# A change to a kernel

A Trainium2 kernel in raw Bass. Each change is traced through the code before it is run; then its result is given, and at the end why.

## The inputs

The reference program's inputs, by name, type and shape:

~~~text
L0_attn_x_bld: float32 [2, 1024, 128]
L0_attn_Wq: float32 [128, 16, 64]
L0_attn_Wkv_down: float32 [128, 32]
L0_attn_Wk_up: float32 [32, 16, 64]
L0_attn_Wv_up: float32 [32, 16, 64]
L0_attn_Wout: float32 [16, 64, 128]
L0_ffn_base_W: float32 [128, 128]
L0_ffn_base_b: float32 [128]
L0_ffn_shared_A: float32 [16, 128]
L0_ffn_shared_B: float32 [128, 16]
L0_ffn_routed_A: float32 [6, 16, 128]
L0_ffn_routed_B: float32 [6, 128, 16]
L0_ffn_router_W: float32 [6, 128]
L0_ffn_router_b: float32 [6]
L0_c: float32 [2, 128]
L0_wmod: float32 [128, 768]
L1_attn_in_proj_w: float32 [384, 128]
L1_attn_in_proj_b: float32 [384]
L1_attn_out_w: float32 [128, 128]
L1_attn_out_b: float32 [128]
L1_ffn_norm_w: float32 [128]
L1_ffn_w_macro: float32 [4, 128]
L1_ffn_w_micro: float32 [4, 2, 128]
L1_ffn_w1: float32 [8, 256, 128]
L1_ffn_w2: float32 [8, 128, 256]
L1_c: float32 [2, 128]
L1_wmod: float32 [128, 768]
~~~

## The kernel

This version passes the check below. Parts that the changes do not touch are left out, as marked.

~~~python
from contextlib import ExitStack
import numpy as np
import concourse.bass as bass
from concourse import mybir
F32 = mybir.dt.float32
F16 = mybir.dt.float16
BF16 = mybir.dt.bfloat16
ALU = mybir.AluOpType
ACT = mybir.ActivationFunctionType
AX = mybir.AxisListType
P = 128
B, L, D = 2, 1024, 128
T = B * L
NT = T // P
CH = 512
NC = T // CH
# ... lines 17 to 20 left out
NH, HD1, WIN, SHIFT = 8, 16, 64, 32
NGR, E1, F1 = 4, 8, 256
UP = 64.0
# ... lines 24 to 66 left out
UNITS = 2 * NC * E1
# ... lines 68 to 78 left out
def program(nc, a, out):
    with ExitStack() as ctx:
        def sb(name, shape, dt=F32):
            return ctx.enter_context(nc.sbuf_tensor(name, shape, dt))
        def sem(name):
            return ctx.enter_context(nc.semaphore(name))
        bank = [ctx.enter_context(nc.psum_tensor(f"bank{i}", [P, CH], F32)) for i in range(2)]
        stT = ctx.enter_context(nc.psum_tensor("stT", [P, 2, 2 * CH], F32))
        bankY = ctx.enter_context(nc.psum_tensor("bankY", [P, CH], F32))
        bankM = ctx.enter_context(nc.psum_tensor("bankM", [P, CH], F32))
# ... lines 89 to 107 left out
        NR = R0 * (E0 + 1)
# ... lines 109 to 119 left out
        head_of = sb("head_of", [P, NH])
        wv_eo = sb("wv_eo", [P, 2, NH // 2, 2 * HD1])
        bq_s = sb("bq_s", [P, 1])
        ga2 = sb("ga2", [P, B])
        ob_v = sb("ob_v", [P, 1])
# ... lines 125 to 131 stand in the diff
        wq_wo = sa("wq_wo", [P, H0, D])
        wk_wv = sa("wk_wv", [P, H0, C0])
        wqT, wo = wq_wo[0:HD0], wq_wo[HD0:P]
# ... lines 135 to 138 left out
        lat_hi = sa("lat_hi", [P, T], F16)
        lat = sa("lat", [97, T], F16)
        latO = sa("latO", [P, NT, C0])
        ones32 = sa("ones32", [P, C0])
        q_hi0 = sa("q_hi0", [P, NG // 2, L], F16)
        q_lo0 = sa("q_lo0", [P, NG // 2, L], F16)
        q_hi = [q_hi0[:], xc[:].bitcast(F16).rearrange("p (g t) -> p g t", t=L)]
        q_lo = [q_lo0[:], sq[:].bitcast(F16).rearrange("p (g t) -> p g t", t=L)]
        q_st = sa("q_st", [97, B * H0, L], F16)
# ... lines 148 to 153 left out
        neg_max = sa("neg_max", [GR * QB, P], F16)
# ... lines 155 to 166 left out
        wx = sb("wx", [P, NT, NR])
        wxT = sb("wxT", [NR, T])
        lowr = sb("lowr", [NR, 2, CH])
# ... lines 170 to 188 stand in the diff
            "c_loaded", "w_attn_loaded", "ident_step", "consts", "csil_step", "silu_ready", "mod_product",
            "gate_step", "x_turned", "xT_ready", "qk_product", "qk_ready", "vo_product", "vo_ready", "lat_product",
            "lat_hi", "lat_top", "lat_ready", "latO_product", "latO_ready", "q_product", "q_hi_ready", "q_lo_ready", "q_staged", "q_lo_later",
# ... lines 192 to 194 left out
        x_loaded = [sem(f"x_loaded{c}") for c in range(NC)]
        q_placed = [sem(f"q_placed{i}") for i in range(len(Q_LOTS))]
        N = {n: sem("n_" + n) for n in ("mean", "centred", "squared", "var", "ln", "rstd", "scaled", "h")}
        W = {n: sem("w_" + n) for n in (
            "small_loaded", "w12_loaded", "consts_b", "logits", "exp_in", "exp_out", "weights_ready",
            "wx_turned", "wxT_ready", "low_product", "low_ready", "ffn_product", "ffn_ready", "x_ffn",
            "prep", "bias_product", "k_product", "k_biased", "hwin_ready", "q_product", "v_product", "q_ready", "k_ready",
            "v_ready", "s_product", "max_ready",
            "sub_ready", "exp_ready", "p_turned", "pT_ready", "o_product", "inv_ready",
# ... lines 204 to 211 stand in the diff
        block = ctx.enter_context(nc.Block())
        def norm_count(k, name, v):
# ... lines 214 to 219 left out
        def need(eng, s, v):
            if not isinstance(v, int) or v > 0:
                eng.wait_ge(s, v)
        def windows(eng, body):
            def slot(j):
                body(j, lambda d: (j - d, (j - d) % 2) if 0 <= j - d < NT else None)
            for j in range(6):
                slot(j)
# ... lines 228 to 230 left out
            for j in range(NT, NT + LAST_STAGE):
                slot(j)
# ... lines 233 to 237 left out
        def need_low(eng, u):
            if u >= 0:
                eng.wait_ge(E["hid_lo_odd" if u % 2 else "hid_lo_even"], u // 2 + 1)
# ... lines 241 to 258 left out
        def _(sp):
            for c in range(NC):
                sp.dma_start(x_rows[:, 4 * c:4 * c + 4, :], x_dram[:, 4 * c:4 * c + 4, :]).then_inc(x_loaded[c], 16)
                if c == 0:
                    sp.dma_start(cT[:, 0, :], a["c0T"]).then_inc(S["c_loaded"], 16)
                    sp.dma_start(cT[:, 1, :], a["c1T"]).then_inc(S["c_loaded"], 16)
                if c == 1:
                    sp.dma_start(wmod[:, 0, :], a["wmod0"]).then_inc(S["c_loaded"], 16)
                    sp.dma_start(wmod[:, 1, :], a["wmod1"]).then_inc(S["c_loaded"], 16)
            sp.dma_start(wqT, a["wqT"]).then_inc(S["w_attn_loaded"], 16)
            sp.dma_start(wkT, a["wkT"]).then_inc(S["w_attn_loaded"], 16)
            sp.dma_start(wvT, a["wvT"]).then_inc(S["w_attn_loaded"], 16)
            sp.dma_start(wo, a["wo"]).then_inc(S["w_attn_loaded"], 16)
            for r in range(GR):
                sp.dma_start(wkv[:, r, :], a["wkv"]).then_inc(S["w_attn_loaded"], 16)
            for dst, name in ((bwT, "bwT"), (downT, "downT"), (up, "up"), (rw, "rw"), (bb, "bb"), (wqkv, "wqkv"),
                              (bqkv, "bqkv"), (owT, "owT"), (ob, "ob"), (nw, "nw"), (wrT, "wrT")):
                sp.dma_start(dst[:], a[name]).then_inc(W["small_loaded"], 16)
            sp.dma_start(rb[:], a["rb"].partition_broadcast(P)).then_inc(W["small_loaded"], 16)
            def place_queries(lot):
                g0, g1 = Q_LOTS[lot]
                sp.wait_ge(S["q_hi_ready"], 2 * g1)
                sp.wait_ge(*((S["q_lo_later"], 2 * g1 - 2) if lot else (S["q_lo_ready"], 2)))
                bq, g2, g3 = g0 // GR, g0 % GR, g0 % GR + g1 - g0
                for j in range(GR):
                    for row, src in ((0, q_hi), (C0, q_lo), (2 * C0, q_hi)):
                        sp.dma_start(q_st[row:row + C0, GR * g0 + j:GR * g1:GR, :],
                                     src[bq][C0 * j:C0 * j + C0, g2:g3, :]).then_inc(q_placed[lot], 16)
            place_queries(0)
            place_queries(1)
            for g in range(NG):
                sp.wait_ge(S["neg_max_ready"], g + 1)
                sp.dma_start(q_st[96:97, GR * g:GR * g + GR, :].rearrange("o j (i t) -> o (j i) t", t=P),
                             neg_max[:]).then_inc(S["max_placed"], 16)
# ... lines 293 to 300 stand in the diff
            sp.wait_ge(S["stored"], 16 * NC)
        @block.gpsimd
        def _(pool):
            pool.memset(identf[:], 0.0).then_inc(S["ident_step"], 1)
            pool.wait_ge(S["ident_step"], 1)
            pool.affine_select(out=identf[:], in_=identf[:], compare_op=ALU.not_equal, fill=1.0, base=0,
                               pattern=[[-1, P]], channel_multiplier=1).then_inc(S["ident_step"], 1)
# ... lines 308 to 313 left out
            pool.affine_select(out=identb[:], in_=identb[:], compare_op=ALU.not_equal, fill=1.0, base=0,
                               pattern=[[-1, P]], channel_multiplier=1).then_inc(S["consts"], 1)
            pool.affine_select(out=maskb[:], in_=maskb[:], compare_op=ALU.is_ge, fill=NEG, base=0,
                               pattern=[[-1, P]], channel_multiplier=1).then_inc(S["consts"], 1)
            pool.wait_ge(S["consts"], 4)
            pool.memset(lat[96:97, :], 1.0).then_inc(S["consts"], 1)
            pool.wait_ge(S["consts"], 5)
            pool.memset(ones32[:], 1.0).then_inc(S["consts"], 1)
# ... lines 322 to 344 stand in the diff
            wv = wqkv[:, 2 * D:3 * D].rearrange("p (n e k) -> p n e k", e=2, k=HD1)
            for e in range(2):
                pool.tensor_copy(wv_eo[:, e, :, e * HD1:(e + 1) * HD1], wv[:, :, e, :]).then_inc(W["pchain"], 1)
            def later_low(g, c):
                n, cs = 2 * g + c, slice(c * CH, (c + 1) * CH)
                pool.wait_ge(S["q_staged"], n - 1)
                pool.tensor_tensor(q_lo[g // GR][:, g % GR, cs], q_stage[n % 2], q_hi[g // GR][:, g % GR, cs],
                                   ALU.subtract).then_inc(S["q_lo_later"], 1)
            def normalise(g):
# ... lines 354 to 356 left out
                pool.tensor_tensor(y_n[:, g % 3, 1, :], y_raw[:, 1, :], ln_sum[:, 1, :], ALU.mult)\
                    .then_inc(S["y_n1_ready"], 1)
            def mask(t):
                for hs in (slice(0, 2), slice(2, 4)):
# ... lines 361 to 363 left out
                    pool.affine_select(out=tri, in_=tri, compare_op=ALU.is_ge, fill=0.0, base=0,
                                       pattern=[[0, 2], [1, P]], channel_multiplier=-1)\
# ... lines 366 to 377 left out
            for t in range(STEPS + 2):
# ... lines 379 to 383 left out
                if 0 <= pp < STEPS // 2:
                    add_pair(pp, slice(2 - 2 * (t % 2), 4 - 2 * (t % 2)))
# ... lines 386 to 392 stand in the diff
                if stage(2):
                    i, q = stage(2)
                    need(pool, W["v_product"], i - 1)
                    pool.sem_inc(S["pool_passed"], 1)
                    pool.tensor_copy(hwin[:, q, :], hT[:, bass.ds(i * P, P)]).then_inc(W["hwin_ready"], 1)
                if stage(0):
                    i, q = stage(0)
                    need(pool, W["s_product"], i - 1)
                    pool.sem_inc(S["pool_passed"], 1)
                    shape = [P, NH, WIN]
                    for w in range(2):
                        pool.tensor_tensor(kx[:, q, w],
                                           kT[:, bass.ds(i * P + w * WIN, WIN)].unsqueeze(1).broadcast_to(shape),
                                           head_of[:].unsqueeze(2).broadcast_to(shape), ALU.mult)\
                            .then_inc(W["k_ready"], 1)
            windows(pool, window)
            for u in range(1, UNITS, 2):
                pool.wait_ge(E["hid_hi"], u + 1)
                pool.tensor_tensor(hidh[:, u % HH, 1, :], hid[:, u % HB, :], hidh[:, u % HH, 0, :], ALU.subtract)\
                    .then_inc(E["hid_lo_odd"], 1)
        @block.tensor
        def _(pe):
            mm = pe.matmul
# ... lines 416 to 603 left out
            for i in range(NT):
                if i % 4 == 0:
                    pe.wait_ge(N["h"], norm_count(1, "h", i // 4 + 1))
                m = mm(bank[0][:, i * E0:(i + 1) * E0], hT[:, i * P:(i + 1) * P], rw[:], start=True, stop=True)
            m.then_inc(W["logits"], 1)
            lowb, outb = (bank[1], bankY), (bankM, bank[0])
            def low(c):
                if c >= 2:
                    pe.wait_ge(W["low_ready"], c - 1)
                mm(lowb[c % 2][0:NR, :], downT[:], hT[:, c * CH:(c + 1) * CH], start=True, stop=True)\
# ... lines 614 to 616 left out
            pe.wait_ge(W["weights_ready"], 1)
# ... lines 618 to 621 left out
            for c in range(NC):
                if c >= 2:
                    pe.wait_ge(W["ffn_ready"], c - 1)
                mm(outb[c % 2][:], bwT[:], hT[:, c * CH:(c + 1) * CH], start=True, stop=False)
                pe.wait_ge(W["low_ready"], c + 1)
                mm(outb[c % 2][:], up[:], lowr[:, c % 2, :], start=False, stop=True).then_inc(W["ffn_product"], 1)
# ... lines 628 to 634 stand in the diff
                pe.wait_ge(N["h"], norm_count(2, "h", (3, 3, h2_count, h2_count)[c]))
                need(pe, W["k_biased"], c - 1)
                mm((bankY, bankM)[c % 2][:], wqkv[:, D:2 * D], hT[:, c * CH:(c + 1) * CH], start=True, stop=True)\
                    .then_inc(W["k_product"], 1)
            def out_product(c):
# ... lines 640 to 642 left out
                mm(bank[c % 2][:], owT[:], oT[:, c * CH:(c + 1) * CH], start=True, stop=True)\
                    .then_inc(W["att_product"], 1)
            def window(j, stage):
                if stage(1):
# ... lines 647 to 649 left out
                    need(pe, W["sub_ready"], i - 1)
                    for w in range(2):
                        m = mm(quad[q][WIN * w:WIN * w + WIN, :], qw[:, q, WIN * w:WIN * w + WIN],
                               kx[:, q, w].rearrange("p h k -> p (h k)"), start=True, stop=True)
# ... lines 654 to 675 left out
                if stage(4):
# ... lines 677 to 681 left out
                    for w in range(2):
                        for r in range(NH // 2):
                            mm(o[32 * r:32 * r + 32, w * WIN:(w + 1) * WIN], vw[:, q, w, 32 * r:32 * r + 32],
                               pT[:, q, r * P + w * WIN:r * P + (w + 1) * WIN], start=True, stop=True)
                    for r in range(NH // 2):
                        m = mm(o[32 * r:32 * r + 32, P:2 * P], ones_eo[:], pT[:, q, r * P:(r + 1) * P],
# ... lines 688 to 697 left out
            def mean(c):
# ... lines 699 to 701 left out
                mm(quad[c % 2], mean_w[:], xT[:, c * CH:(c + 1) * CH], start=True, stop=True).then_inc(N["mean"], 1)
            def var(k, c):
                pe.wait_ge(N["squared"], norm_count(k, "squared", c + 1))
                if k < 5:
# ... lines 706 to 712 stand in the diff
                    to = bank[1][:]
# ... lines 714 to 720 stand in the diff
                m.then_inc(E["logits"], 1)
# ... lines 722 to 728 stand in the diff
            def turn_out(c):
                pe.wait_ge(x_final, c + 1)
                need(pe, S["out_rows"], c)
                for i in range(4):
                    m = pe.transpose(bankM[:, i * P:(i + 1) * P], xT[:, (4 * c + i) * P:(4 * c + i + 1) * P],
                                     identf[:])
                m.then_inc(S["out_turned"], 1)
            def first_product(u):
                q, e = u // E1, u % E1
                cs = slice(q % NC * CH, (q % NC + 1) * CH)
                if e == 0:
                    pe.wait_ge(E["xn_lo"], q + 1)
                need(pe, E["act"], u - 1)
                for f in range(2):
                    at = e * F1 + f * P
                    for t, (wp, xp) in enumerate(((0, 0), (0, 1), (1, 0))):
# ... lines 745 to 757 stand in the diff
                if e == 0:
                    need(pe, E["z"], q - 1)
                    if q in (3, 5):
                        pe.wait_ge(N["ln"], norm_count(5, "ln", q - 1))
                for n, (f, wp, hp) in enumerate([(f, *p) for f in range(2) for p in ((0, 0), (0, 1), (1, 0))]):
                    at = (2 * e + f) * P
                    m = mm(bank[q % 2][:], w2h[:, wp, at:at + P], hidh[:, u % HH, hp, f * CH:(f + 1) * CH],
                           start=(e == 0 and n == 0), stop=(e == E1 - 1 and n == 5))
# ... lines 766 to 774 left out
            logits(0, 0)
# ... lines 776 to 780 left out
            turn_weights(0, 1)
            pe.wait_ge(W["w_lo"], 2)
# ... lines 783 to 791 stand in the diff
                    var(5, 2 * h)
                    var(5, 2 * h + 1)
                if s == 4:
# ... lines 795 to 802 stand in the diff
                    turn_out(OUT_AT.index(u))
                second_product(u)
            turn_out(NC - 1)
        @block.scalar
        def _(act):
            A = nc.scalar.activation
            act.preload_act_table_set("natural_log_exp_and_others")
            act.wait_ge(S["c_loaded"], 64)
            A(csil[:, 0, :], cT[:].rearrange("p l b -> p (l b)"), ACT.Exp, scale=-1.0).then_inc(S["csil_step"], 1)
            for c in range(NC):
                act.wait_ge(S["x_turned"], c + 1)
                A(xT[:, c * CH:(c + 1) * CH], quad[c], ACT.Copy).then_inc(S["xT_ready"], 1)
            def norm(k, eps, centre):
                for i in range(NC + 1):
                    if i < NC:
                        cs = slice(i * CH, (i + 1) * CH)
                        act.wait_ge(N["centred"], norm_count(k, "centred", i + 1))
                        A(sq[:, cs], xc[:, cs], ACT.Square).then_inc(N["squared"], 1)
                    if i >= 1:
                        cs = slice((i - 1) * CH, i * CH)
                        act.wait_ge(N["var"], norm_count(k, "var", i))
                        A(rstd[:, cs], quad[2 + (i - 1) % 2], ACT.Ln, bias=epsc[:, eps:eps + 1]).then_inc(N["ln"], 1)
                        act.wait_ge(N["ln"], norm_count(k, "ln", i))
                        A(rstd[:, cs], rstd[:, cs], ACT.Exp, scale=-0.5).then_inc(N["rstd"], 1)
            norm(0, 0, True)
            act.wait_ge(S["qk_product"], 1)
            A(qk[:], bank[0][:], ACT.Copy, scale=HD0 ** -0.5).then_inc(S["qk_ready"], 1)
            def latents(c):
                act.wait_ge(S["lat_product"], c + 1)
                cs = slice(c * CH, (c + 1) * CH)
                A(lat_hi[:, cs], bank[c % 2][:], ACT.Copy).then_inc(S["lat_hi"], 1)
                A(lat[0:2 * C0, cs], bank[c % 2][0:2 * C0, :], ACT.Copy).then_inc(S["lat_top"], 1)
            def queries(g, c):
                n = 2 * g + c
                act.wait_ge(S["q_product"], n + 1)
                A(q_hi[g // GR][:, g % GR, c * CH:(c + 1) * CH], q_bank(n), ACT.Copy).then_inc(S["q_hi_ready"], 1)
                if n >= 2:
                    need(act, S["q_lo_later"], n - 3)
                    A(q_stage[n % 2], q_bank(n), ACT.Copy).then_inc(S["q_staged"], 1)
# ... lines 842 to 845 left out
            def exps(t, part):
# ... lines 847 to 853 left out
                for j in (2 * part, 2 * part + 1):
                    e = 4 * t + j
                    act.wait_ge(S["st_ready"], e + 1)
                    A(probs_of(t)[:, j, 0:width], bank[e % 2][:, 0:width], ACT.Exp).then_inc(S["exp_done"], 1)
            def move_y(g, c):
# ... lines 859 to 861 left out
                A(y_raw[:, c, :], bankY[:], ACT.Copy).then_inc(S["y_moved"], 1)
            def log_sum(g, c):
# ... lines 864 to 866 left out
                A(ln_sum[:, c, :], bankM[:], ACT.Ln).then_inc(S["ln_done"], 1)
            def inverse(g, c):
                act.wait_ge(S["ln_done"], 2 * g + c + 1)
                A(ln_sum[:, c, :], ln_sum[:, c, :], ACT.Exp, scale=-1.0).then_inc(S["inv_ready"], 1)
            def negate_max(g):
# ... lines 872 to 874 left out
                A(neg_max[:], quad[2][0:GR * QB, 0:P], ACT.Copy, scale=-1.0).then_inc(S["neg_max_ready"], 1)
# ... lines 876 to 896 left out
            norm(1, 0, True)
            act.wait_ge(W["exp_in"], 1)
# ... lines 899 to 905 stand in the diff
            outb = (bankM, bank[0])
            for c in range(NC):
# ... lines 908 to 910 left out
                A(ffn[:, c % 2, :], outb[c % 2][:], ACT.Identity, bias=bb[:]).then_inc(W["ffn_ready"], 1)
            norm(2, 0, True)
            act.wait_ge(W["prep"], 1)
            for c in range(NC):
                act.wait_ge(W["k_product"], c + 1)
                A(kT[:, c * CH:(c + 1) * CH], (bankY, bankM)[c % 2][:], ACT.Identity, bias=bqkv[:, 1:2])\
                    .then_inc(W["k_biased"], 1)
            def window(j, stage):
                if stage(2):
                    i, q = stage(2)
                    act.wait_ge(W["sub_ready"], i + 1)
                    need(act, W["p_turned"], i - 1)
                    A(pw[:, q], sub[:, q], ACT.Exp).then_inc(W["exp_ready"], 1)
# ... lines 924 to 929 left out
                if stage(3):
# ... lines 931 to 933 left out
                    A(pT[:, q], quad[2 + q][:], ACT.Copy).then_inc(W["pT_ready"], 1)
# ... lines 935 to 939 left out
            for c in range(NC):
# ... lines 941 to 943 left out
                A(ffn[:, c % 2, :], bank[c % 2][:], ACT.Identity, bias=ob_v[:]).then_inc(W["att_ready"], 1)
            def square(k, c):
# ... lines 946 to 951 left out
                cs = slice(c * CH, (c + 1) * CH)
                A(sq[:, cs], (xc if k == 3 else z)[:, cs], ACT.Square).then_inc(N["squared"], 1)
            def inv_root(k, c):
                cs = slice(c * CH, (c + 1) * CH)
                bank_v = quad[2 + c % 2] if k < 5 else (bankM, bank[1])[c % 2][:]
                act.wait_ge(N["var"], norm_count(k, "var", c + 1))
                A(rstd[:, cs], bank_v, ACT.Ln, bias=epsc[:, min(k, 4) - 3:min(k, 4) - 2]).then_inc(N["ln"], 1)
                act.wait_ge(N["ln"], norm_count(k, "ln", c + 1))
                A(rstd[:, cs], rstd[:, cs], ACT.Exp, scale=-0.5).then_inc(N["rstd"], 1)
            def xn_high(k, c):
                act.wait_ge(E["xn"], NC * k + c + 1)
                if k:
                    act.wait_ge(E["pre"], E1 * (c + 1))
                A(xnh[:, 0, c * CH:(c + 1) * CH], xc[:, c * CH:(c + 1) * CH], ACT.Copy).then_inc(E["xn_hi"], 1)
# ... lines 966 to 974 stand in the diff
                    .then_inc(S["out_rows"], 1)
            square(3, 0)
# ... lines 977 to 989 left out
            exp_logits(0, 0)
            square(4, 2)
# ... lines 992 to 1000 stand in the diff
                A(hid[:, u % HB, :], stT[:, u % 2, :], ACT.Silu, scale=1.0 / UP).then_inc(E["act"], 1)
            def hidden_high(u):
                act.wait_ge(E["hid_w"], u + 1)
                need(act, E["y"], u - HH + 1)
                A(hidh[:, u % HH, 0, :], hid[:, u % HB, :], ACT.Copy).then_inc(E["hid_hi"], 1)
            for u in range(UNITS + 2):
                k, h, s = next_half(u - AHEAD) if u < UNITS else (0, 0, -1)
# ... lines 1008 to 1015 left out
                    xn_high(k, 2 * h)
                    xn_high(k, 2 * h + 1)
# ... lines 1018 to 1024 stand in the diff
                    hidden_high(u - 2)
                if u < UNITS:
                    silu(u)
            rows_out(NC - 1)
        def add_ffn(dve, V, c):
            dve.wait_ge(W["ffn_ready"], c + 1)
            cs = slice(c * CH, (c + 1) * CH)
            V.scalar_tensor_tensor(out=xT[:, cs], in0=ffn[:, c % 2, :], scalar=mod[:, 0, 5, c // 2:c // 2 + 1],
                                   in1=xT[:, cs], op0=ALU.mult, op1=ALU.add).then_inc(W["x_ffn"], 1)
# ... lines 1034 to 1039 left out
        def _(dve):
# ... lines 1041 to 1052 left out
            def centre(k):
                for c in range(NC):
                    cs = slice(c * CH, (c + 1) * CH)
                    dve.wait_ge(N["mean"], norm_count(k, "mean", c + 1))
                    V.tensor_tensor(xc[:, cs], xT[:, cs], quad[c % 2], ALU.subtract).then_inc(N["centred"], 1)
# ... lines 1058 to 1069 left out
            def norm(k, l, sh, sc, shifted=False):
                if k:
                    centre(k)
                for c in range(NC):
# ... lines 1074 to 1076 left out
                    V.scalar_tensor_tensor(out=xc[:, cs], in0=xc[:, cs], scalar=mod[:, l, sc, b:b + 1],
                                           in1=rstd[:, cs], op0=ALU.mult, op1=ALU.mult).then_inc(N["scaled"], 1)
# ... lines 1079 to 1088 left out
            def queries(g, c):
# ... lines 1090 to 1092 left out
                V.tensor_tensor(q_lo[g // GR][:, g % GR, cs], q_bank(n), q_hi[g // GR][:, g % GR, cs],
                                ALU.subtract).then_inc(S["q_lo_ready"], 1)
# ... lines 1095 to 1099 left out
            V.tensor_copy(vo[:].rearrange("p g d -> p (g d)"), bankM[:]).then_inc(S["vo_ready"], 1)
            dve.wait_ge(S["latO_product"], 1)
            V.tensor_copy(latO[:], bankY[:].rearrange("p (n c) -> p n c", c=C0)).then_inc(S["latO_ready"], 1)
# ... lines 1103 to 1164 left out
            def top_two(x, w, tiny):
# ... lines 1166 to 1168 left out
                other = x.unsqueeze(2).broadcast_to([P, NT, n, n])
                own = x.unsqueeze(3).broadcast_to([P, NT, n, n])
                then(V.tensor_tensor(g, other, own, ALU.is_gt))
                then(V.tensor_tensor(q, other, own, ALU.is_equal))
                then(V.tensor_tensor(q, q, earlier[:, 0:n, 0:n].unsqueeze(1).broadcast_to([P, NT, n, n]), ALU.mult))
# ... lines 1174 to 1177 left out
                then(V.tensor_tensor(w, x, r, ALU.mult))
                s1 = st[:, 4, :, 0:1]
                then(V.tensor_reduce(s1, w.unsqueeze(2), AX.X, ALU.add))
                then(V.tensor_scalar(s1, s1, tiny, None, ALU.add))
                then(V.reciprocal(s1, s1))
                then(V.tensor_tensor(w, w, s1.broadcast_to([P, NT, n]), ALU.mult))
            norm(1, 0, 3, 4)
            dve.wait_ge(W["logits"], 1)
            l0 = lg[:, :, 0:E0]
            then(V.tensor_tensor(l0, bank[0][:, 0:NT * E0].rearrange("p (t e) -> p t e", e=E0),
                                 rb[:].unsqueeze(1).broadcast_to([P, NT, E0]), ALU.add))
# ... lines 1189 to 1195 stand in the diff
            V.tensor_copy(wx[:, :, R0:NR].rearrange("p t (e r) -> p t e r", r=R0),
                          wts[:, :, 0:E0].unsqueeze(3).broadcast_to([P, NT, E0, R0])).then_inc(W["weights_ready"], 1)
            lowb = (bank[1], bankY)
            for c in range(NC):
# ... lines 1200 to 1203 left out
                V.tensor_tensor(lowr[:, c % 2, :], lowb[c % 2][0:NR, :], wxT[:, c * CH:(c + 1) * CH], ALU.mult)\
# ... lines 1205 to 1208 left out
            then(V.tensor_scalar(bq_s[:], bqkv[:, 0:1], HD1 ** -0.5, None, ALU.mult))
            V.tensor_scalar(ga2[:], mod[:, 1, 2, :], 2.0, None, ALU.mult).then_inc(W["prep"], 1)
            norm(2, 1, 0, 1, shifted=True)
            dve.wait_ge(W["bias_product"], 1)
# ... lines 1213 to 1219 stand in the diff
                    i, q = stage(5)
                    dve.wait_ge(W["o_product"], i + 1)
                    o = (bankY, bankM)[q]
                    V.reciprocal(inv_w[:, q, :], o[:, P:2 * P]).then_inc(W["inv_ready"], 1)
                    dve.wait_ge(W["inv_ready"], i + 1)
                    V.tensor_tensor(oT[:, bass.ds(i * P, P)], o[:, 0:P], inv_w[:, q, :], ALU.mult)\
                        .then_inc(W["o_ready"], 1)
                if stage(1):
                    i, q = stage(1)
                    s4 = quad[q].rearrange("p (h k) -> p h k", h=NH)
# ... lines 1230 to 1232 left out
                    need(dve, W["exp_ready"], i - 1)
                    V.tensor_tensor(sub[:, q], s4, mx[:, q, :].unsqueeze(2).broadcast_to([P, NH, WIN]),
                                    ALU.subtract).then_inc(W["sub_ready"], 1)
            windows(dve, window)
            def add_attention(c):
                dve.wait_ge(W["att_ready"], c + 1)
                b = c // 2
                for to, at, m in shifted_pieces_back(c):
                    V.scalar_tensor_tensor(out=xT[:, to:to + m], in0=ffn[:, c % 2, at:at + m],
                                           scalar=ga2[:, b:b + 1], in1=xT[:, to:to + m], op0=ALU.mult,
                                           op1=ALU.add).then_inc(W["x_att"], 1)
            def centre_chunk(c):
                cs = slice(c * CH, (c + 1) * CH)
                dve.wait_ge(N["mean"], norm_count(3, "mean", c + 1))
                V.tensor_tensor(xc[:, cs], xT[:, cs], quad[c % 2], ALU.subtract).then_inc(N["centred"], 1)
            def modulate(c):
                cs, b = slice(c * CH, (c + 1) * CH), c // 2
                dve.wait_ge(N["rstd"], norm_count(3, "rstd", c + 1))
                V.scalar_tensor_tensor(out=xc[:, cs], in0=xc[:, cs], scalar=mod[:, 1, 4, b:b + 1],
                                       in1=rstd[:, cs], op0=ALU.mult, op1=ALU.mult).then_inc(N["scaled"], 1)
                dve.wait_ge(N["scaled"], norm_count(3, "scaled", c + 1))
                V.tensor_scalar(z[:, cs], xc[:, cs], mod[:, 1, 3, b:b + 1], None, ALU.add).then_inc(N["h"], 1)
            def rms(k, c):
                cs = slice(c * CH, (c + 1) * CH)
                dve.wait_ge(N["rstd"], norm_count(4 + k, "rstd", c + 1))
                V.scalar_tensor_tensor(out=xc[:, cs], in0=z[:, cs], scalar=nw[:], in1=rstd[:, cs],
                                       op0=ALU.mult, op1=ALU.mult).then_inc(E["xn"], 1)
            def xn_low(k, c):
# ... lines 1261 to 1273 stand in the diff
                    i.then_inc(W["dchain"], 1)
                dve.wait_ge(W["dchain"], chain2[0])
# ... lines 1276 to 1285 left out
            def route(k, h, step):
                if step == 0:
                    dve.wait_ge(E["logits"], 2 * k + h + 1)
                    both(V.tensor_copy(lgh, bankM[:, 0:HT * 12].rearrange("p (t e) -> p t e", e=12)))
                    lm, lu = lgh[:, :, 0:NGR], lgh[:, :, NGR:12].rearrange("p t (g e) -> p t g e", e=2)
                    both(V.tensor_reduce(stm, lm.unsqueeze(2), AX.X, ALU.max),
                         V.tensor_reduce(stu, lu, AX.X, ALU.max))
                    both(V.tensor_tensor(lm, lm, stm.broadcast_to([P, HT, NGR]), ALU.subtract))
                    V.tensor_tensor(lu, lu, stu.unsqueeze(3).broadcast_to([P, HT, NGR, 2]), ALU.subtract)\
                        .then_inc(E["exp_in"], 1)
                if step == 1:
                    dve.wait_ge(E["exp_out"], 2 * k + h + 1)
# ... lines 1298 to 1315 left out
                if step == 4:
# ... lines 1317 to 1320 left out
                    V.tensor_tensor(w4[:, :, :, 1], best, w4[:, :, :, 0], ALU.subtract)\
                        .then_inc(E["weights_ready"], 1)
            def add_mixed(q):
                cs = slice(q % NC * CH, (q % NC + 1) * CH)
                dve.wait_ge(E["y"], E1 * (q + 1))
                V.scalar_tensor_tensor(out=z[:, cs], in0=bank[q % 2][:], scalar=1.0 / UP, in1=z[:, cs],
                                       op0=ALU.mult, op1=ALU.add).then_inc(E["z"], 1)
            def final(c):
                cs = slice(c * CH, (c + 1) * CH)
                dve.wait_ge(E["z"], NC + c + 1)
                V.scalar_tensor_tensor(out=xT[:, cs], in0=z[:, cs], scalar=mod[:, 1, 5, c // 2:c // 2 + 1],
                                       in1=xT[:, cs], op0=ALU.mult, op1=ALU.add).then_inc(x_final, 1)
# ... lines 1333 to 1349 left out
            modulate(3)
            route(0, 0, 2)
            route(0, 0, 3)
# ... lines 1353 to 1365 stand in the diff
                V.tensor_tensor(hidh[:, u % HH, 1, :], hid[:, u % HB, :], hidh[:, u % HH, 0, :], ALU.subtract)\
                    .then_inc(E["hid_lo_even"], 1)
            weigh_hidden(0)
            weigh_hidden(1)
            for u in range(UNITS):
                k, h, s = next_half(u - 1)
                at = u - 1
                if at % E1 == 0 and at > 0:
                    add_mixed(at // E1 - 1)
# ... lines 1375 to 1377 left out
                if s == 7:
                    xn_low(k, 2 * h)
# ... lines 1380 to 1387 stand in the diff
                    hidden_low(u)
                if u + 2 < UNITS:
# ... lines 1390 to 1392 left out
def kernel(**inputs):
# ... lines 1394 to 1396 left out
    lay = {
        "x": v["L0_attn_x_bld"],
        "c0T": v["L0_c"].T, "c1T": v["L1_c"].T, "wmod0": v["L0_wmod"], "wmod1": v["L1_wmod"],
# ... lines 1400 to 1402 left out
        "bwT": v["L0_ffn_base_W"].T, "bb": v["L0_ffn_base_b"][:, None],
        "downT": np.concatenate([v["L0_ffn_shared_A"][None], v["L0_ffn_routed_A"]]).reshape(-1, D).T,
        "up": np.concatenate([v["L0_ffn_shared_B"][None], v["L0_ffn_routed_B"]]).transpose(0, 2, 1).reshape(-1, D),
        "rw": v["L0_ffn_router_W"].T, "rb": v["L0_ffn_router_b"],
        "wqkv": v["L1_attn_in_proj_w"].T, "bqkv": v["L1_attn_in_proj_b"].reshape(3, D).T,
# ... lines 1408 to 1423 left out
~~~

## The check

Each version is built for the chip and then run in the instruction-level simulator with its race detector on. The run must end, and the outputs must be finite and agree with the reference within bounds. A version can fail by a data race, a semaphore race, a deadlock, NaN or inf, wrong values, a read of memory that it has not written, or a refusal by the build. The simulator fills memory that was never written with NaN and refuses most reads of bytes that still belong to an earlier tile.

## Change 1, to the kernel above

~~~diff
--- before.py
+++ after.py
@@ -125,7 +125,6 @@
         ones_eo = sb("ones_eo", [P, 2 * HD1])
         nw = sb("nw", [P, 1])
         wrT = sb("wrT", [P, NGR + E1])
-        spread = sb("spread", [104, E1, P], F16)
         attn = ExitStack()
         def sa(name, shape, dt=F32):
             return attn.enter_context(nc.sbuf_tensor(name, shape, dt))
@@ -170,19 +169,21 @@
         ffn = sb("ffn", [P, 2, CH])
         hwin = sb("hwin", [P, 2, P])
         qw = sb("qw", [P, 2, P])
-        kx = sb("kx", [P, 2, 2, NH, WIN])
+        cb1 = sb("cb1", [P, E1, CH])
+        kx = cb1[:, 0:4, :].rearrange("p (q w) (h k) -> p q w h k", q=2, h=NH)
         vw = sb("vw", [P, 2, 2, P])
         mx = sb("mx", [P, 2, NH])
-        sub = sb("sub", [P, 2, NH, WIN])
-        pw = sb("pw", [P, 2, NH, WIN])
+        sub = cb1[:, 4:6, :].rearrange("p q (h k) -> p q h k", h=NH)
+        pw = cb1[:, 6:8, :].rearrange("p q (h k) -> p q h k", h=NH)
         pT = sb("pT", [P, 2, NH // 2 * P])
         inv_w = sb("inv_w", [P, 2, P])
-        w1 = sb("w1", [P, E1 * F1])
-        w2 = sb("w2", [P, E1 * F1])
+        w12 = sb("w12", [P, 2, E1 * F1])
+        w1, w2 = w12[:, 0, :], w12[:, 1, :]
         w1h = sb("w1h", [P, 2, E1 * F1], F16)
         w2h = sb("w2h", [P, 2, E1 * F1], F16)
         xnh = sb("xnh", [P, 2, T], F16)
-        cT16 = sb("cT16", [104, T], F16)
+        cT32 = wxT[0:E1, :]
+        cbw = [w12[:].rearrange("p n (a t) -> p (n a) t", t=CH), cb1[:]]
         hid = sb("hid", [P, HB, 2 * CH])
         hidh = sb("hidh", [P, HH, 2, 2 * CH], F16)
         S = {n: sem(n) for n in (
@@ -204,8 +205,8 @@
             "o_ready", "att_product", "att_ready", "x_att",
             "w_hi", "w_lo", "dchain", "pchain")}
         E = {n: sem("e_" + n) for n in (
-            "xn", "xn_hi", "xn_lo", "logits", "exp_in", "exp_out", "weights_ready", "cw_turned", "c_hi", "c_lo", "pre", "act",
-            "hid_w", "hid_hi", "hid_lo_even", "hid_lo_odd", "y", "cb", "z")}
+            "xn", "xn_hi", "xn_lo", "logits", "exp_in", "exp_out", "weights_ready", "cw_turned", "cw_moved", "cw_spread",
+            "pre", "act", "hid_w", "hid_hi", "hid_lo_even", "hid_lo_odd", "y", "z")}
         x_final = sem("x_final")
         x_dram = a["x"].rearrange("b (n p) d -> p (b n) d", p=P)
         out_dram = out.rearrange("b (n p) d -> p (b n) d", p=P)
@@ -293,8 +294,16 @@
                 if g < 2:
                     place_queries(2 + g)
             sp.wait_ge(S["x_updated"], NG)
-            sp.dma_start(w1[:], a["w1"]).then_inc(W["w12_loaded"], 16)
-            sp.dma_start(w2[:], a["w2"]).then_inc(W["w12_loaded"], 16)
+            sp.dma_start(w1, a["w1"]).then_inc(W["w12_loaded"], 16)
+            sp.dma_start(w2, a["w2"]).then_inc(W["w12_loaded"], 16)
+            for q in range(2 * NC):
+                c = q % NC
+                sp.wait_ge(E["cw_moved"], q + 1)
+                if q >= 2:
+                    sp.wait_ge(E["hid_w"], E1 * (q - 1))
+                for e in range(E1):
+                    sp.dma_start(cbw[q % 2][:, e, :], cT32[e:e + 1, c * CH:(c + 1) * CH].unsqueeze(1).broadcast_to([1, P, CH]))\
+                        .then_inc(E["cw_spread"], 16)
             for c in range(NC):
                 sp.wait_ge(S["out_rows"], c + 1)
                 sp.dma_start(out_dram[:, 4 * c:4 * c + 4, :], x_rows[:, 4 * c:4 * c + 4, :]).then_inc(S["stored"], 16)
@@ -322,23 +331,18 @@
             pool.memset(part_max[:], -3e38).then_inc(S["consts"], 1)
             pool.memset(earlier[:], 1.0).then_inc(W["pchain"], 1)
             pool.memset(head_of[:], 1.0).then_inc(W["pchain"], 1)
-            pool.memset(spread[:], 0.0).then_inc(W["pchain"], 1)
             pool.memset(wv_eo[:], 0.0).then_inc(W["pchain"], 1)
             pool.memset(ones_eo[:], 1.0).then_inc(W["pchain"], 1)
-            pool.wait_ge(W["pchain"], 5)
+            pool.wait_ge(W["pchain"], 4)
             pool.affine_select(out=earlier[:], in_=earlier[:], compare_op=ALU.is_ge, fill=0.0, base=-1,
                                pattern=[[1, E0], [-1, E0]], channel_multiplier=0).then_inc(W["pchain"], 1)
             pool.affine_select(out=head_of[:], in_=head_of[:], compare_op=ALU.is_ge, fill=0.0, base=0,
                                pattern=[[-HD1, NH]], channel_multiplier=1).then_inc(W["pchain"], 1)
-            pool.affine_select(out=spread[:], in_=spread[:], compare_op=ALU.not_equal, fill=1.0, base=0,
-                               pattern=[[-1, E1], [0, P]], channel_multiplier=1).then_inc(W["pchain"], 1)
             pool.affine_select(out=ones_eo[:], in_=ones_eo[:], compare_op=ALU.is_ge, fill=0.0, base=0,
                                pattern=[[-WIN, 2], [0, HD1]], channel_multiplier=1).then_inc(W["pchain"], 1)
-            pool.wait_ge(W["pchain"], 9)
+            pool.wait_ge(W["pchain"], 7)
             pool.affine_select(out=head_of[:], in_=head_of[:], compare_op=ALU.is_ge, fill=0.0, base=HD1 - 1,
                                pattern=[[HD1, NH]], channel_multiplier=-1).then_inc(W["pchain"], 1)
-            pool.affine_select(out=spread[:], in_=spread[:], compare_op=ALU.not_equal, fill=1.0, base=-96,
-                               pattern=[[-1, E1], [0, P]], channel_multiplier=1).then_inc(W["pchain"], 1)
             pool.affine_select(out=ones_eo[:], in_=ones_eo[:], compare_op=ALU.is_ge, fill=0.0, base=WIN - 1,
                                pattern=[[WIN, 2], [0, HD1]], channel_multiplier=-1).then_inc(W["pchain"], 1)
             pool.wait_ge(W["small_loaded"], 16 * 12)
@@ -386,7 +390,6 @@
             normalise(NG - 1)
             pool.wait_ge(S["x_updated"], NG)
             pool.memset(wx[:, :, 0:R0], 1.0).then_inc(W["consts_b"], 1)
-            pool.memset(cT16[0:96, :], 0.0).then_inc(W["consts_b"], 1)
             pool.wait_ge(N["h"], norm_count(2, "h", h2_count))
             pool.wait_ge(W["k_biased"], NC)
             def window(j, stage):
@@ -628,7 +631,7 @@
                 if c + 2 < NC:
                     low(c + 2)
             norm(2, lambda e, c: e.wait_ge(W["x_ffn"], c + 1), True)
-            pe.wait_ge(W["pchain"], 14)
+            pe.wait_ge(W["pchain"], 11)
             mm(bank[0][:, 2 * P:2 * P + 1], owT[:], bqkv[:, 2:3], start=True, stop=True)\
                 .then_inc(W["bias_product"], 1)
             for c in range(NC):
@@ -706,7 +709,7 @@
                     pe.wait_ge(N["ln"], norm_count(k, "ln", c + 1) - 2)
                     to = quad[2 + c % 2]
                 elif c % 2 == 0:
-                    pe.wait_ge(E["c_lo"], NC + c)
+                    pe.wait_ge(E["cw_moved"], NC + c)
                     to = bankM[:]
                 else:
                     pe.wait_ge(E["z"], c + 1)
@@ -714,7 +717,7 @@
                 mm(to, mean_w[:], sq[:, c * CH:(c + 1) * CH], start=True, stop=True).then_inc(N["var"], 1)
             def logits(k, h):
                 pe.wait_ge(E["xn"], NC * k + 2 * h + 2)
-                need(pe, E["c_lo"], NC * k + 2 * h)
+                need(pe, E["cw_moved"], NC * k + 2 * h)
                 for i in range(NT // 2):
                     at = (NT // 2 * h + i) * P
                     m = mm(bankM[:, i * 12:(i + 1) * 12], xc[:, at:at + P], wrT[:], start=True, stop=True)
@@ -722,7 +725,7 @@
             def turn_weights(k, c):
                 pe.wait_ge(E["weights_ready"], 2 * k + c // 2 + 1)
                 if c % 2:
-                    pe.wait_ge(E["c_lo"], NC * k + c)
+                    pe.wait_ge(E["cw_moved"], NC * k + c)
                 for i in range(4):
                     m = pe.transpose(bankM[0:E1, i * P:(i + 1) * P], wts[:, 4 * (c % 2) + i, :], identf[:])
                 m.then_inc(E["cw_turned"], 1)
@@ -745,13 +748,6 @@
                         m = mm(stT[:, u % 2, f * CH:(f + 1) * CH], w1h[:, wp, at:at + P],
                                xnh[:, xp, cs], start=(t == 0), stop=(t == 2))
                 m.then_inc(E["pre"], 1)
-            def spread_weights(u):
-                q, e = u // E1, u % E1
-                cs = slice(q % NC * CH, (q % NC + 1) * CH)
-                if e == 0:
-                    pe.wait_ge(E["c_lo"], q + 1)
-                need(pe, E["hid_w"], u)
-                mm(bankY[:], spread[:, e, :], cT16[:, cs], start=True, stop=True).then_inc(E["cb"], 1)
             def second_product(u):
                 q, e = u // E1, u % E1
                 need_low(pe, u)
@@ -783,9 +779,7 @@
             pe.wait_ge(N["ln"], norm_count(4, "ln", NC))
             first_product(0)
             first_product(1)
-            spread_weights(0)
             first_product(2)
-            spread_weights(1)
             for u in range(UNITS):
                 k, h, s = next_half(u)
                 if s == 1 and k == 1:
@@ -795,8 +789,6 @@
                     logits(k, h)
                 if u + AHEAD < UNITS:
                     first_product(u + AHEAD)
-                if u + 2 < UNITS:
-                    spread_weights(u + 2)
                 if s in (11, 14):
                     turn_weights(k, 2 * h + s // 14)
                 if u in OUT_AT:
@@ -899,7 +891,7 @@
             A(pr[:, :, 0:E0], lg[:, :, 0:E0], ACT.Exp).then_inc(W["exp_out"], 1)
             act.wait_ge(W["w12_loaded"], 32)
             for dst, src in ((w1h, w1), (w2h, w2)):
-                A(dst[:, 0, :], src[:], ACT.Copy, scale=UP).then_inc(W["w_hi"], 1)
+                A(dst[:, 0, :], src, ACT.Copy, scale=UP).then_inc(W["w_hi"], 1)
             for c in range(NC):
                 act.wait_ge(W["wx_turned"], c + 1)
                 A(wxT[:, c * CH:(c + 1) * CH], quad[c][0:NR, :], ACT.Copy).then_inc(W["wxT_ready"], 1)
@@ -966,9 +958,11 @@
             def exp_logits(k, h):
                 act.wait_ge(E["exp_in"], 2 * k + h + 1)
                 A(pr[:, 0:NT // 2], lg[:, 0:NT // 2], ACT.Exp).then_inc(E["exp_out"], 1)
-            def weights_high(k, c):
+            def move_weights(k, c):
                 act.wait_ge(E["cw_turned"], NC * k + c + 1)
-                A(cT16[0:E1, c * CH:(c + 1) * CH], bankM[0:E1, :], ACT.Copy).then_inc(E["c_hi"], 1)
+                if k:
+                    act.wait_ge(E["cw_spread"], 16 * E1 * (c + 1))
+                A(cT32[:, c * CH:(c + 1) * CH], bankM[0:E1, :], ACT.Copy).then_inc(E["cw_moved"], 1)
             def rows_out(c):
                 act.wait_ge(S["out_turned"], c + 1)
                 A(x_rows[:, 4 * c:4 * c + 4, :].rearrange("p n d -> p (n d)"), bankM[:], ACT.Copy)\
@@ -992,9 +986,8 @@
             square(4, 3)
             inv_root(4, 2)
             inv_root(4, 3)
-            act.wait_ge(W["consts_b"], 2)
-            weights_high(0, 0)
-            weights_high(0, 1)
+            move_weights(0, 0)
+            move_weights(0, 1)
             def silu(u):
                 act.wait_ge(E["pre"], u + 1)
                 need_low(act, u - HB)
@@ -1018,7 +1011,7 @@
                 if s == 6:
                     exp_logits(k, h)
                 if s in (11, 14):
-                    weights_high(k, 2 * h + s // 14)
+                    move_weights(k, 2 * h + s // 14)
                 if u - AHEAD - 1 in OUT_AT:
                     rows_out(OUT_AT.index(u - AHEAD - 1))
                 if u >= 2:
@@ -1189,7 +1182,7 @@
             softmax_in(l0.unsqueeze(2), 0)
             V.tensor_copy(st[:, 5, :, 0:1], st[:, 0, :, 0:1]).then_inc(W["exp_in"], 1)
             dve.wait_ge(W["exp_out"], 1)
-            dve.wait_ge(W["pchain"], 14)
+            dve.wait_ge(W["pchain"], 11)
             softmax_out(pr[:, :, 0:E0].unsqueeze(2), 1)
             top_two(pr[:, :, 0:E0], wts[:, :, 0:E0], 1e-6)
             dve.wait_ge(W["consts_b"], 1)
@@ -1213,7 +1206,7 @@
             V.tensor_tensor(ob_v[:], bank[0][:, 2 * P:2 * P + 1], ob[:], ALU.add).then_inc(W["prep"], 1)
             for n, (dst, src) in enumerate(((w1h, w1), (w2h, w2))):
                 dve.wait_ge(W["w_hi"], n + 1)
-                V.scalar_tensor_tensor(out=dst[:, 1, :], in0=src[:], scalar=UP, in1=dst[:, 0, :],
+                V.scalar_tensor_tensor(out=dst[:, 1, :], in0=src, scalar=UP, in1=dst[:, 0, :],
                                        op0=ALU.mult, op1=ALU.subtract).then_inc(W["w_lo"], 1)
             def window(j, stage):
                 if stage(5):
@@ -1261,13 +1254,6 @@
                 cs = slice(c * CH, (c + 1) * CH)
                 dve.wait_ge(E["xn_hi"], NC * k + c + 1)
                 V.tensor_tensor(xnh[:, 1, cs], xc[:, cs], xnh[:, 0, cs], ALU.subtract).then_inc(E["xn_lo"], 1)
-            def weights_low(k, c):
-                cs = slice(c * CH, (c + 1) * CH)
-                dve.wait_ge(E["c_hi"], NC * k + c + 1)
-                if k == 0 and c == 0:
-                    dve.wait_ge(W["consts_b"], 2)
-                V.tensor_tensor(cT16[96:104, cs], bankM[0:E1, :], cT16[0:E1, cs], ALU.subtract)\
-                    .then_inc(E["c_lo"], 1)
             def both(*ins):
                 chain2[0] += len(ins)
                 for i in ins:
@@ -1353,13 +1339,11 @@
             rms(0, 2)
             route(0, 0, 4)
             rms(0, 3)
-            weights_low(0, 0)
-            weights_low(0, 1)
             def weigh_hidden(u):
                 dve.wait_ge(E["act"], u + 1)
-                dve.wait_ge(E["cb"], u + 1)
+                dve.wait_ge(E["cw_spread"], 16 * (u + 1))
                 h2 = hid[:, u % HB, :].rearrange("p (f t) -> p f t", f=2)
-                V.tensor_tensor(h2, bankY[:].unsqueeze(1).broadcast_to([P, 2, CH]), h2, ALU.mult)\
+                V.tensor_tensor(h2, cbw[u // E1 % 2][:, u % E1, :].unsqueeze(1).broadcast_to([P, 2, CH]), h2, ALU.mult)\
                     .then_inc(E["hid_w"], 1)
             def hidden_low(u):
                 dve.wait_ge(E["hid_hi"], u + 1)
@@ -1380,8 +1364,6 @@
                     xn_low(k, 2 * h + 1)
                 if s in ROUTE_AT:
                     route(k, h, ROUTE_AT.index(s))
-                if s in (12, 15):
-                    weights_low(k, 2 * h + s // 15)
                 if u in OUT_AT:
                     final(OUT_AT.index(u))
                 if u % 2 == 0:
~~~

### Trace

1. Hunks in order.
- Buffers: `spread` and `cT16` go. `cb1` [P, 8, 512] holds `kx`, `sub` and `pw` as views. `w12` holds `w1`/`w2`. `cT32 = wxT[0:E1, :]`; `cbw` is the pair (w12 view, cb1).
- Semaphores: `c_hi`, `c_lo`, `cb` go; `cw_moved`, `cw_spread` come.
- SP: a loop of 8 chunks × 8 broadcast DMAs into `cbw[q % 2]`, all on `cw_spread`.
- Pool: the `spread` set-up and the `cT16` memset go; pchain waits become 4 and 7.
- PE: pchain 14 becomes 11; `c_lo` waits become `cw_moved`; `spread_weights` (bankY) goes.
- ACT: `weights_high` becomes `move_weights` into `cT32`, with a `cw_spread` wait for k=1; the `consts_b` 2 wait goes.
- DVE: pchain 11; `weights_low` goes; `weigh_hidden` waits `cw_spread` and reads `cbw` instead of bankY.

2. Sizes. `kx` was 2·2·8·64·4 = 8192 bytes, `sub` and `pw` 4096 each: 16384 in all. `cb1` is 8·512·4 = 16384. `w12` is 2·2048·4 = 16384, as before. `spread` (2048) and `cT16` (4096) are saved, so SBUF shrinks. The views: cb1[:, 0:4] splits as q=2, w=2, with 512 = 8·64; 4:6 and 6:8 split as q=2 each. The w12 view gives 2·4 = 8 rows of 512. All shapes agree.

3. pchain. Memsets are `earlier`, `head_of`, `wv_eo`, `ones_eo`: 4. Three selects make 7. Two more make 9, and the two `wv_eo` copies make 11. The old sum was 5+4+3+2 = 14. The new constants 4, 7, 11 match the increments printed.

4. consts_b. The remaining increment is the `wx` memset, 1. The printed waiter asks for 1; both printed waits for 2 are removed.

5. Is the new DMA legal? Source `cT32[e:e+1, ...].unsqueeze(1).broadcast_to([1, P, CH])` stays in partition e with a step of 0 over 128; destination is [P, CH]. The leading 1 against a 2-D side also occurs in the `neg_max` DMA, in the opposite direction. A source may repeat, and the destination names each element once through dim 0. On the SBUF side, reading one partition 128 times is legal: no later dim steps partitions. Both outer non-1 dims are 128, so by the page "DMA: Bandwidth & Descriptors" of the Trainium skill the copy spreads over 16 engines.

6. Does the q=0 write hit live `w1`/`w2`? DVE reads them in the `w_lo` instructions. SP waits `cw_moved` 1; ACT's move waits `cw_turned`; PE's turn waits `weights_ready`, and PE also waits `w_lo` 2 after turn_weights(0, 1) at the latest. DVE's `E["weights_ready"]` comes from `route(0, 0, 4)`, long after the `w_lo` instructions in DVE's in-order queue, and ACT's own `src` reads precede `w_hi`, on which DVE waited. The overlay is dead by then.

7. Does the q=1 write hit live `kx`/`sub`/`pw`? The window loop's uses of them end before the attention projection, which feeds `x_att`, the third norm, z, and the routing that leads to `cw_moved` 2. The readers of `kx` (PE scores) and `sub` (ACT Exp) are upstream of `o_product`, and so is the turn of `pw`. No live use remains.

8. `cT32` over `wxT`. DVE read `wxT` for the last `lowr` before `low_ready` 4, which the ffn products need; move_weights(0, 0) is far downstream. Initialised: ACT writes rows 0..7 for chunk c before `cw_moved` c+1, and SP waits q+1. Chunk and count agree: q=0, 1 after the first two moves, q=2, 3 after those at s = 11 and 14.

9. bankM. The c odd turn waits `cw_moved` NC*k+c: for k=0, c=1 that is 1, after ACT's copy out. `logits` waits NC*k+2h. DVE no longer reads bankM for the weights, so ACT's increment is the only reader's mark.

10. Reuse of `cbw`. For q=2, SP waits `hid_w` 8: units 0..7 are weighed. For q=7 it waits 48: units 40..47, q=5. The slot is free. A cycle? `hid_w` 8 needs only spreads of q=0, already issued. Output stores come after q=7, and nothing printed in the unit loop waits on `stored`. No cycle appears; `next_half` and `OUT_AT` are in omitted lines.

11. Now the `cw_spread` counts. SP issues, for q=0, e = 0..7 with no wait between them, each `.then_inc(E["cw_spread"], 16)`; if `cw_moved` is 2, q=1 follows with `if q >= 2` false, so up to 16 DMAs share one semaphore. DVE's first wait is `cw_spread` >= 16·(0+1) = 16, before reading `cbw[0][:, 0, :]`. Can other increments meet it?

12. Each DMA's 16 is sixteen +1 writes, one per SDMA engine, as its share lands. The same DMA page states that completion is not FIFO per issuing engine and that two DMAs in flight on one semaphore let a wait pass before the earlier DMA has landed. Example: engines 0..7 finish e=0 and e=1 while engines 8..15 have finished neither: the count is 8·2 = 16, and partitions 64..127 of row 0 are still old `w1` bytes. Nothing else guards row 0: `E["act"]` is about `hid`.

13. Middle trip: u=3 waits 64 with e=4..7 also in flight, so e=4's increments can fill the count. u=7 waits 128; with q=1 in flight q=1's increments can fill it. Last: u=63 waits 1024, the full total, which is sound, but u=56..62 are not. No SP wait on `cw_spread` separates any two DMAs within a q.

14. ACT, k=1, c=0 waits 128 before overwriting chunk 0 of `cT32`. On its own that total could include q=1's increments. By then, though, many units have been weighed, which needs further counts; this is a side matter.

15. Do the earlier shared DMA semaphores differ? `c_loaded` is waited at 64 for four DMAs, `w12_loaded` at 32 for two, `small_loaded` at 16·12 for twelve: full totals. `x_loaded` and `q_placed` are lists, one semaphore per group. So the intermediate wait on several DMAs in flight is new at `weigh_hidden`.

16. `weigh_hidden` operands: `cbw` and `h2` both start at partition 0 in SBUF, fp32, same quadrant; legal.

17. Weighing. Space, overlays, pchain, bankM and slot reuse hold. The fault is the intermediate wait `dve.wait_ge(E["cw_spread"], 16 * (u + 1))` against eight or more unordered DMAs on one semaphore. It is met at u=0, on every schedule in the sense that the increments are never ordered. The underlying read of `cbw` is unordered as well, but the first description is a wait that different increments can meet. The forecast is a semaphore race, with a data race as the nearest alternative.

Verdict before the run: it fails with a semaphore race (chance of passing: 8 in 100).

### Result

The version failed with a semaphore race.

~~~text
SemaphoreRace: DVE (I-7628) waits for semaphore $213 e_cw_spread >= 16, which can be met by SP (I-156) (incremented it to 16) and also by SP (I-165) (incremented it to 144): on hardware the wait may pass after either.
~~~

## Trying a fix

Steps 11 and 12 found it. SP's I-156 (to 16) is q=0, e=0; I-165 (to 144, the ninth sixteen) is q=1, e=0. DVE's I-7628, waiting for 16, is `weigh_hidden(0)`. Step 14's ACT wait shares the slip and needs the same cure: per-slot totals.

~~~diff
--- before.py
+++ after.py
@@ -206,6 +206,7 @@
             "w_hi", "w_lo", "dchain", "pchain")}
         E = {n: sem("e_" + n) for n in (
-            "xn", "xn_hi", "xn_lo", "logits", "exp_in", "exp_out", "weights_ready", "cw_turned", "cw_moved", "cw_spread",
+            "xn", "xn_hi", "xn_lo", "logits", "exp_in", "exp_out", "weights_ready", "cw_turned", "cw_moved",
             "pre", "act", "hid_w", "hid_hi", "hid_lo_even", "hid_lo_odd", "y", "z")}
+        cw_spread = [sem(f"e_cw_spread{i}") for i in range(2)]
         x_final = sem("x_final")
         x_dram = a["x"].rearrange("b (n p) d -> p (b n) d", p=P)
@@ -304,5 +305,5 @@
                 for e in range(E1):
                     sp.dma_start(cbw[q % 2][:, e, :], cT32[e:e + 1, c * CH:(c + 1) * CH].unsqueeze(1).broadcast_to([1, P, CH]))\
-                        .then_inc(E["cw_spread"], 16)
+                        .then_inc(cw_spread[q % 2], 16)
             for c in range(NC):
                 sp.wait_ge(S["out_rows"], c + 1)
@@ -962,5 +963,5 @@
                 act.wait_ge(E["cw_turned"], NC * k + c + 1)
                 if k:
-                    act.wait_ge(E["cw_spread"], 16 * E1 * (c + 1))
+                    act.wait_ge(cw_spread[c % 2], 16 * E1 * (c // 2 + 1))
                 A(cT32[:, c * CH:(c + 1) * CH], bankM[0:E1, :], ACT.Copy).then_inc(E["cw_moved"], 1)
             def rows_out(c):
@@ -1342,5 +1343,5 @@
             def weigh_hidden(u):
                 dve.wait_ge(E["act"], u + 1)
-                dve.wait_ge(E["cw_spread"], 16 * (u + 1))
+                dve.wait_ge(cw_spread[u // E1 % 2], 16 * E1 * (u // E1 // 2 + 1))
                 h2 = hid[:, u % HB, :].rearrange("p (f t) -> p f t", f=2)
                 V.tensor_tensor(h2, cbw[u // E1 % 2][:, u % E1, :].unsqueeze(1).broadcast_to([P, 2, CH]), h2, ALU.mult)\
~~~

Each wait now asks for whole groups of eight DMAs, 128 per chunk in a slot. Chunk q+2 increments that semaphore only after `hid_w` shows chunk q weighed, so after q's increments landed. All eight DMAs issue without a wait between them, so waiting for the group adds no cycle. One more semaphore is used and no SBUF. A fault in the overlays or in ordering that `c_lo` and `cb` once gave could still show. Chance of passing: 85 in 100.

The patched version passed the check.

The pass confirms that whole-group totals on two slot semaphores cure the race in the simulator; the patched version was not run on a chip. It gives up the overlap of a chunk's first weighing with its other seven broadcasts. That ACT's wait "needs the same cure" is unproven: no run tested that wait alone, though splitting the semaphore meant rewriting it.

## Why change 1 failed

The deciding rule is in the message and in the Trainium skill's "DMA: Bandwidth & Descriptors": DMA completions are not FIFO, so DMAs in flight on one semaphore can fill each other's count. Before the change, `cb` was raised by PE's matmuls into `bankY`, which complete in program order, so an intermediate count was sound. A chip would be harmed too: DVE could multiply by stale `w1` bytes (not run).

The trace in hindsight. The forecast before the first run was right. Steps 11 and 12 decided it.

Step 17 is false in "the increments are never ordered": SP's `hid_w` wait, `E1 * (q - 1)`, puts every broadcast of q=2 and later behind the u=0 wait. Only the other 15 of q=0 and q=1 stay unordered with it. Step 10 had the order behind `hid_w` right.

Step 14 left ACT's wait for 128 open. The failing run does not settle it, and the patched version makes it ask for whole groups of its slot. The increments of the next group of that slot come only after `hid_w` shows the earlier chunk weighed, so after the increments that the wait counts. Step 15's "is new" rests partly on left-out lines: the waits on `w_attn_loaded` and `max_placed` are not printed. Step 7 also leans on left-out window lines. The patched version keeps the overlays, views and pchain counts of steps 2 to 8, so those doubts close for the simulator.

To carry over. When a change feeds a consumer from several DMAs on one semaphore, check for each wait that every increment it does not count is ordered after the wait, or after the increments that it counts. DMAs in flight together give no such order, so use a semaphore per in-flight piece, or wait for the whole group and order the next group's increments in one of those two ways.
